# A change to a kernel

A Trainium2 kernel in raw Bass. Each change is traced through the code before it is run; then its result is given, and at the end why.

## The inputs

From the reference program:

~~~python
kernel_name = 'mk_adaln_ffn_d2_seqx_r4_7b47c7'
~~~

The reference program's inputs, by name, type and shape:

~~~text
x: float32 [16, 256, 256]
fside_16xSxS_0: float32 [16, 256, 256]
cond_64: float32 [16, 64]
mask_BxS_bk0: bool [16, 256]
L0_cond_g_in: float32 [256]
L0_cond_null_attn_bias: float32 [16]
L0_cond_Wq: float32 [256, 1024]
L0_cond_Wkv: float32 [256, 128]
L0_cond_Wo: float32 [1024, 256]
L0_cond_g_out: float32 [256]
L0_ffn_router_w: float32 [8, 256]
L0_ffn_W1: float32 [8, 256, 1024]
L0_ffn_b1: float32 [8, 1024]
L0_ffn_W2: float32 [8, 1024, 256]
L0_ffn_b2: float32 [8, 256]
L1_cond_wt: float32 [8, 256]
L1_cond_wg: float32 [8, 64]
L1_cond_w_gate: float32 [8, 256, 128]
L1_cond_w_up: float32 [8, 256, 128]
L1_cond_w_down: float32 [8, 128, 256]
L1_cond_sw_gate: float32 [256, 256]
L1_cond_sw_up: float32 [256, 256]
L1_cond_sw_down: float32 [256, 256]
L1_ffn_gate_w: float32 [8, 256]
L1_ffn_gate_b: float32 [8]
L1_ffn_expert_w: float32 [8, 256, 256]
L1_ffn_expert_b: float32 [8, 256]
~~~

## The kernel

This version passes the check below. Parts that the changes do not touch are left out, as marked.

~~~python
import numpy as np
def kernel_body(
    nc, x, side, cond_t, null_kv, mask, g_in, null_bias, wq, wkv, wo, router_t,
    w1, b1, w2, b2, wt_t, wg_t, moe_gate, moe_up, moe_down, sw_gate, sw_up, sw_down,
    gate_w_t, gate_b, expert_w_t, expert_b, g_out, out,
):
    from contextlib import ExitStack
    import concourse.bass as bass
    from concourse import mybir
    F32 = mybir.dt.float32
    BF16 = mybir.dt.bfloat16
    F16 = mybir.dt.float16
# ... lines 13 to 17 left out
    P = 128
    B, S, D = 16, 256, 256
    KD = D // P
# ... lines 21 to 23 left out
    H, DH = 16, 64
    INNER = H * DH
    NPAIR = H // 2
# ... lines 27 to 30 left out
    QL = S // 4
    KEY0 = S - QL
    LW = QL + 1
    NTW = B // 2
# ... lines 35 to 38 left out
    TILES_L = (B * QL + E0 + E0 * (P - 1)) // P
# ... lines 40 to 51 left out
    with ctx:
        def sb(name, shape, dt=F32):
            return ctx.enter_context(nc.sbuf_tensor(name, shape, dt))
        def sem(name):
            return ctx.enter_context(nc.semaphore(name))
        psum = ctx.enter_context(nc.psum_tensor("psum", [P, 8, 512], F32))
        bank = [psum[:, k, :] for k in range(8)]
# ... lines 59 to 64 left out
            def take(self, *shape, rows=P):
                n = int(np.prod(shape))
                ap = self.base[0:rows, self.at:self.at + n]
                self.at += n
                assert self.at <= self.base.shape[1], self.at
                if len(shape) == 2:
                    ap = ap.rearrange("p (a b) -> p a b", b=shape[1])
                if len(shape) == 3:
                    ap = ap.rearrange("p (a b c) -> p a b c", b=shape[1], c=shape[2])
                return ap
        ident = sb("ident", [P, P])
        ones = sb("ones", [P, P])
        before = sb("before", [P, P])
# ... lines 78 to 96 left out
        A = Arena(arena)
        wq_s = A.take(KD, INNER)
        wkv_r = A.take(KD, 2 * DH)
        wk_s = A.take(KD, P)
        wv_s = A.take(KD, DH)
        wo_s = A.take(NPAIR, D)
# ... lines 103 to 106 left out
        L = Arena(arena)
        L.at = A.at
# ... lines 109 to 111 left out
        q_t = A.take(NPAIR, S)
        k_t = A.take(1 + S)
        v_s = A.take(NB, DH)
        v_last = A.take(NB, DH)
        null_v = A.take(DH)
# ... lines 117 to 122 left out
        p_last = A.take(NB, 2, NPAIR)
        nmax = A.take(NSIM, 2)
        psum_row = A.take(NPR, 2)
        rinv = A.take(NPR, 2)
        at_t = A.take(NPAIR, S)
        mask_u8 = A.take(B * S // 4, rows=1).bitcast(U8)
        bias_l = L.take(NPAIR, LW)
        x_l = L.take(NTW, D)
        o_l = L.take(NTW + 1, D)
        h_l = L.take(NTW + 1, D)
        xn_l = L.take(D)
# ... lines 134 to 140 stand in the diff
        at_l = L.take(NPAIR, P)
        at_null = L.take(P)
        nm_l = [L.take(NPAIR) for _ in range(2)]
        rs_l = [L.take(NPAIR) for _ in range(2)]
        st_l = L.take(NTW + 1, 6)
        mv_l = L.take(NTW + 1, 2)
        rstd_l = L.take(NTW + 1)
        ht_l = tokens[:, 0:NTW + 1, :]
        pen_u8 = L.take(B * QL // 4).bitcast(U8)
        pen_l = L.take(B, QL)
        bias_p = [L.take(NPAIR, LW) for _ in range(2)]
# ... lines 152 to 189 left out
        slot = sb("slot", [P, NC])
# ... lines 191 to 260 left out
        assert E0 * NF * D + Z.at >= L.at
# ... lines 262 to 356 left out
        both = Q.take(E1, NC)
# ... lines 358 to 381 left out
        h_late = nc.dram_tensor("h_late", [1 + B * QL, D], F32, kind="Internal").ap()
# ... lines 383 to 389 left out
        ld_bias = sem("ld_bias")
# ... lines 391 to 406 left out
        x_ps = sem("x_ps")
        x_ev = sem("x_ev")
        k_ps = sem("k_ps")
        k_ev = sem("k_ev")
        q_ps = sem("q_ps")
        q_ev = sem("q_ev")
        v_ps = sem("v_ps")
        v_ev = sem("v_ev")
# ... lines 415 to 512 left out
        l_sub, l_e, l_p, l_t, l_tc, l_pv = simmed, exped, normed, turned, pt_ev, pv
        l_ac, l_oc, l_ht, l_htc, l_lg, late_qk = at_ev, o_ev, h_ps, h_ev, lg_ps, scores
# ... lines 515 to 555 left out
        def _(sp):
# ... lines 557 to 574 left out
            for t in range(2):
                sp.dma_start(x_l[t * QL:(t + 1) * QL, :, :], late_x[t, KEY0:S, :, :]).then_inc(ld_x[0], 16)
            for dst, src in (
                (gin[:, :], g_in), (wkv_r, wkv.rearrange("(k p) n -> p k n", p=P)),
                (wq_s, wq.rearrange("(k p) n -> p k n", p=P)), (nb_bc[:, :], null_bias.partition_broadcast(P)),
                (nk_col[0:DH, :], null_kv[0:1, :].rearrange("a d -> d a")),
                (nk_col[DH:P, :], null_kv[0:1, :].rearrange("a d -> d a")),
                (nv_col[0:DH, :], null_kv[1:2, :].rearrange("a d -> d a")),
                (nv_col[DH:P, :], null_kv[1:2, :].rearrange("a d -> d a")),
# ... lines 584 to 587 left out
            with sp.If(general):
# ... lines 589 to 594 left out
                sp.dma_start(null_v[0:1, :], null_kv[1:2, :]).then_inc(ld_bias, 16)
                sp.dma_start(bias[:, :, 1:W0], side[:, 0:P, 0:P].rearrange("h q k -> q h k")).then_inc(ld_bias, 16)
                sp.dma_start(bias[:, :, W0 + 1:SW], side[:, P:S, :].rearrange("h q k -> q h k")).then_inc(ld_bias, 16)
                sp.dma_start(wo_s, wo.rearrange("(j p) n -> p j n", p=P)).then_inc(ld_wo, 16)
                sp.dma_start(big_w[:, :], w1).then_inc(ld_w1, 16)
                sp.wait_ge(o_ps, B)
                sp.dma_start(w2_s, w2.rearrange("p (e k d) -> p e k d", e=E0, k=NF)).then_inc(ld_w2, 16)
                with sp.Fori(0, NC // 4) as r:
                    for u in range(4):
                        sp.wait_ge(hnorm, 4 * r + u + 1)
                        sp.dma_start(h_dram[bass.ds((4 * r + u) * P, P), :], h_n[u]).then_inc(h_st[u], 16)
                load_x()
            with sp.Else():
                for t in range(2):
# ... lines 609 to 615 stand in the diff
                sp.dma_start(big_w[:, :], w1).then_inc(ld_w1, 16)
                sp.wait_ge(hnorm, NTW + 1)
                sp.dma_start(h_late[0:1, :], h_l[0:1, NTW, :]).then_inc(l_hs, 16)
                sp.dma_start(h_late[1:, :].rearrange("(c p) d -> p c d", p=P), h_l[:, 0:NTW, :]).then_inc(l_hs, 16)
                sp.wait_ge(l_ht, (NTW + 2) // 2)
                sp.wait_ge(l_hs, 32)
                sp.dma_start(w2_s, w2.rearrange("p (e k d) -> p e k d", e=E0, k=NF)).then_inc(ld_w2, 16)
                sp.wait_ge(l_lg, 1)
                load_x()
            sp.wait_ge(table, 1)
            sp.wait_ge(got[0], 16)
# ... lines 627 to 634 left out
            def store_tiles(tiles, rows, late):
# ... lines 636 to 639 left out
                with sp.Fori(0, E0 // 2 if late else (tiles - 1) // 2) as r:
# ... lines 641 to 661 left out
            for k in range(KD):
                for half, src in enumerate((moe_gate, moe_up)):
# ... lines 664 to 674 left out
            with sp.Fori(0, TILES2 // RT) as r:
# ... lines 676 to 688 left out
            with sp.If(more_gates(sp)):
                with sp.Fori(0, B) as b:
# ... lines 691 to 696 left out
        def _(pool):
            pool.memset(ident[:, :], 0.0).then_inc(const, 1)
# ... lines 699 to 706 left out
            pool.affine_select(out=ident[:, :], in_=ident[:, :], compare_op=ALU.not_equal, fill=1.0, base=0,
# ... lines 708 to 724 left out
            with pool.If(general):
# ... lines 726 to 730 left out
                pool.memset(e_first[0:1, 0:1], 1.0).then_inc(gconst, 1)
                pool.memset(slot[:, :], 1.0).then_inc(slots, 1)
                pool.iota(token_i[:, :], [[P, NC]], base=0, channel_multiplier=1).then_inc(slots, 1)
                pool.memset(reserved[:, :], 0.0).then_inc(slots, 2)
                pool.wait_ge(ld_bias, 48)
                for c0 in (1, W0 + 1 + P):
                    pool.affine_select(out=bias[:, :, c0:c0 + P], in_=bias[:, :, c0:c0 + P], compare_op=ALU.is_ge, fill=-BIG,
                                       base=0, pattern=[[0, H], [-1, P]], channel_multiplier=1).then_inc(gconst, 1)
                pool.wait_ge(gsetup, NGSETUP)
                pool.sem_inc(gconst, 1)
                with pool.Fori(0, B) as b:
# ... lines 742 to 748 stand in the diff
                        pool.wait_ge(gconst, 1)
                    rows = bias_l[t * QL:(t + 1) * QL, :, 0:QL]
                    pool.affine_select(out=rows, in_=rows, compare_op=ALU.is_ge, fill=-BIG, base=0,
                                       pattern=[[0, NPAIR], [-1, QL]], channel_multiplier=1).then_inc(gconst, 1)
                pool.wait_ge(gconst, 2)
                pool.iota(token_i[:, 0:NTW], [[P, NTW]], base=1, channel_multiplier=1).then_inc(slots, 1)
                pool.wait_ge(slots, 1)
                for t in range(2):
                    pool.iota(seq_i[t * QL:(t + 1) * QL, :], [[2 * KEY0, NTW]], base=(t + 1) * KEY0, channel_multiplier=0).then_inc(slots, 1)
                pool.wait_ge(slots, 3)
                pool.iota(row_i[:, :], [[KEY0, B]], base=-CAPACITY, channel_multiplier=1).then_inc(slots, 1)
                pool.wait_ge(gsetup, 5)
                for t in range(2):
                    pool.tensor_copy(bias_p[t][:, :, QL], bias_l[:, :, QL]).then_inc(slots, 1)
                pool.wait_ge(slots, 6)
                def masked_bias(c, first):
                    for t in range(2):
                        if not first:
                            hold(pool, l_sub, 2 * c - 1 + t)
                        pool.tensor_tensor(bias_p[t][:, :, 0:QL], bias_l[:, :, 0:QL],
                                           pen_l[:, bass.ds(2 * c + t, 1), :].broadcast_to([P, NPAIR, QL]), ALU.add).then_inc(l_bp, 1)
                masked_bias(0, True)
                with pool.Fori(1, NTW) as c:
# ... lines 772 to 798 left out
            def expert_rows(rows, first):
                for i in range(first, NC):
                    c = UNIT_CHUNKS[i]
                    if i >= first + NU:
                        pool.wait_ge(a_x1, i - NU + 1)
                    gather_rows(yg[i % NU], rows, pos_i[:, c:c + 1], a_got[i % NU // 4])
                    if first:
# ... lines 806 to 812 left out
            with pool.Fori(SH_X // 2, SH_T // 2) as r:
# ... lines 814 to 840 left out
        def _(pe):
            pe.sem_inc(g_ps, 2)
            b_s, b_t, b_pv, b_a, b_b = bank[0:2], bank[2:4], bank[4:6], bank[6], bank[7]
            def project_x(b, first):
                pe.wait_ge(xnorm, b + 1)
                if not first:
                    pe.wait_ge(o_ev, b)
                for k in range(KD):
                    for n in range(NB):
                        mm = pe.transpose(b_a[:, k * S + n * P:k * S + (n + 1) * P], xn[:, n, k * P:(k + 1) * P], ident[:, :])
                mm.then_inc(x_ps, 1)
                pe.wait_ge(x_ev, b + 1)
                if not first:
                    pe.wait_ge(v_ev, b)
                for k in range(KD):
                    mm = pe.matmul(b_b[:, 0:S], wk_s[:, k, :], xn_t[:, k, 1:1 + S], start=k == 0, stop=k == KD - 1)
                mm.then_inc(k_ps, 1)
                for j in range(4):
                    bk = (b_a, b_b)[j % 2]
                    if j == 1:
                        pe.wait_ge(k_ev, b + 1)
                    if j >= 2:
                        pe.wait_ge(q_ev, 4 * b + j - 1)
                    for i in range(2):
                        for k in range(KD):
                            c = (2 * j + i) * P
                            mm = pe.matmul(bk[:, i * S:(i + 1) * S], wq_s[:, k, c:c + P], xn_t[:, k, 1:1 + S],
                                           start=k == 0, stop=k == KD - 1)
                    mm.then_inc(q_ps, 1)
            def project_v(b):
                pe.wait_ge(q_ev, 4 * b + 4)
                for n in range(NB):
                    o = b_b[:, S + n * DH:S + (n + 1) * DH]
# ... lines 874 to 877 left out
                for n in range(NB):
                    o = b_b[96:P, S + P + n * DH:S + P + (n + 1) * DH]
# ... lines 880 to 882 left out
            def qk(b, s):
                g, bk = b * H + s, b_s[s % 2]
                half = slice(DH * (s % 2), DH * (s % 2) + DH)
                if s == 0:
                    pe.wait_ge(q_ev, 4 * b + 4)
                    pe.wait_ge(k_ev, b + 1)
# ... lines 889 to 895 left out
            def turn(b, s):
# ... lines 897 to 899 left out
                for n, c0 in enumerate((0, W0, W0 + P)):
                    mm = pe.transpose(bk[:, n * P:(n + 1) * P], pn[:, s % NPN, c0:c0 + P], ident[:, :])
                mm.then_inc(turned, 1)
            def weigh(b, s):
                g, j = b * H + s, s // 2
                pe.wait_ge(pt_ev, g + 1 + T_FREE)
                if s == 0:
                    pe.wait_ge(v_ev, b + 1)
                if s % 4 == 0:
                    pe.wait_ge(at_ev, 4 * b + s // 4 + 1)
                o = b_pv[(s // 4) % 2][DH * (s % 2):DH * (s % 2) + DH, (j % 2) * S:(j % 2) * S + S]
                pe.matmul(o, v_s[:, 0, :], p_t[:, s % NPT, 0:S], start=True, stop=False)
                pe.matmul(o[:, P:S], v_s[:, 1, :], p_t[:, s % NPT, S:S + P], start=False, stop=True).then_inc(pv, 1)
            def last_keys(b):
                pe.wait_ge(normed, (b + 1) * H + NPR)
                pe.wait_ge(pt_ev, (b + 1) * H - 1 + T_FREE)
                for n in range(NB):
                    for hf in range(2):
                        mm = pe.matmul(b_t[0][DH * hf:DH * hf + DH, n * NPAIR:(n + 1) * NPAIR], v_last[96:P, n, :],
                                       p_last[96:P, n, hf, :], start=True, stop=True)
                mm.then_inc(last_ps, 1)
            def project_o(b):
                pe.wait_ge(at_done, b + 1)
                for n in range(NB):
                    for j in range(NPAIR):
                        mm = pe.matmul(b_a[:, n * D:(n + 1) * D], at_t[:, j, n * P:(n + 1) * P], wo_s[:, j, :],
                                       start=j == 0, stop=j == NPAIR - 1)
# ... lines 927 to 945 left out
            def turn_late_x(c):
                pe.wait_ge(xnorm, c + 1)
                for k in range(KD):
                    mm = pe.transpose(bank[7][:, k * P:(k + 1) * P], xn_l[:, k * P:(k + 1) * P], ident[:, :])
                mm.then_inc(x_ps, 1)
            def project_late_kv(c):
                pe.wait_ge(x_ev, c + 1)
                for k in range(KD):
                    pe.matmul(bank[7][:, 2 * P:3 * P], wk_s[:, k, :], xt_l[:, k, :], start=k == 0, stop=k == KD - 1)
                for t in range(2):
                    for k in range(KD):
# ... lines 957 to 969 stand in the diff
                        half, m, to = slice(u * DH, (u + 1) * DH), j // 2, slice(j % 2 * QL, (j % 2 + 1) * QL)
                        mm = pe.matmul(bank[2 * t + u][to, m * LW:(m + 1) * LW], q_l[half, j, t * QL:(t + 1) * QL],
                                       k_l[half, t, :], start=True, stop=True)
# ... lines 973 to 1018 stand in the diff
                for c in range(NC):
                    if c % (NC // 2) == 0:
                        pe.wait_ge(cpart, 2 * r + 1 + c // (NC // 2))
                    mm = pe.matmul(bank[6][:, 0:w], one_b, cmp_s[:, c * w:(c + 1) * w], start=c == 0, stop=c == NC - 1)
                mm.then_inc(csum, 1)
            def search_and_table():
                with pe.Fori(0, NSTEP // 3) as r:
                    for u in range(3):
                        count(3 * r + u)
                pe.wait_ge(cpart, 2 * NSTEP + 1)
                pe.matmul(bank[6][:, 0:E0], ones[:, :], part, start=True, stop=True).then_inc(csum, 1)
                for n, what in enumerate((tie, above)):
# ... lines 1031 to 1040 left out
            def late_rank_and_table():
                pe.wait_ge(l_in, 1)
                for c in range(NTW):
                    mm = pe.transpose(bank[c // 4][:, c % 4 * P:(c % 4 + 1) * P], key_l[:, c:c + 1].broadcast_to([P, P]), ident[:, :])
# ... lines 1045 to 1047 left out
                for t in range(2):
                    mm = pe.matmul(bank[2 + t][:, 0:NTW], ones[t * QL:(t + 1) * QL, :], like_null[t * QL:(t + 1) * QL, :], start=True, stop=True)
# ... lines 1050 to 1067 left out
            def rows_in(i, u, turn_no):
                hold(pe, got[u], 16 * turn_no + 16)
                pe.wait_ge(g_ev, i)
                for k in range(KD):
                    mm = pe.transpose(bank[0][:, k * P:(k + 1) * P], gath[u][:, k * P:(k + 1) * P], ident[:, :])
# ... lines 1073 to 1082 left out
            def turn_up(j, u):
# ... lines 1084 to 1086 left out
                for f in range(NF):
                    mm = pe.transpose(bank[3 + f // 4][:, (f % 4) * P:(f % 4 + 1) * P], act1[u][:, f * P:(f + 1) * P], ident[:, :])
# ... lines 1089 to 1097 left out
            def experts(tiles):
# ... lines 1099 to 1108 left out
                with pe.Fori(0, (tiles - 1) // 2) as r:
# ... lines 1110 to 1119 left out
            with pe.If(general):
# ... lines 1121 to 1130 left out
                with pe.Fori(0, B - 1) as b:
# ... lines 1132 to 1134 left out
                with pe.Fori(0, NC // 4) as r:
                    for half in range(2):
                        for u in (2 * half, 2 * half + 1):
# ... lines 1138 to 1140 left out
                            for k in range(KD):
                                mm = pe.transpose(bank[u % 2][:, k * P:(k + 1) * P], h_n[u][:, k * P:(k + 1) * P], ident[:, :])
                            mm.then_inc(h_ps, 1)
                        for u in (2 * half, 2 * half + 1):
                            c = 4 * r + u
                            pe.wait_ge(h_ev, c + 1 + 2)
                            for k in range(KD):
                                mm = pe.matmul(bank[7][:, bass.ds(c * E0, E0)], h_t[u % 2][:, k, :], router_g[:, k, 0:E0],
                                               start=k == 0, stop=k == KD - 1)
                            mm.then_inc(lg_ps, 1)
                search_and_table()
                experts(TILES)
            with pe.Else():
                pe.wait_ge(setup, NSETUP)
# ... lines 1155 to 1169 stand in the diff
                for c in range(NTW + 1):
                    pe.wait_ge(hnorm, c + 1)
                    if c == 0:
                        pe.wait_ge(l_oc, NTW + 1)
                    for k in range(KD):
                        mm = pe.transpose(bank[c // 2][:, (c % 2 * KD + k) * P:(c % 2 * KD + k + 1) * P], h_l[:, c, k * P:(k + 1) * P],
                                          ident[:, :])
                    if c % 2 or c == NTW:
                        mm.then_inc(l_ht, 1)
                for g in range(NTW // 2):
                    pe.wait_ge(l_htc, g + 1)
# ... lines 1181 to 1188 left out
                for n in range(2):
                    mm = pe.transpose(bank[5][:, n * P:(n + 1) * P], lgt_s[:, n * P:(n + 1) * P], ident[:, :])
# ... lines 1191 to 1193 left out
            def turn_x1(v):
# ... lines 1195 to 1197 left out
                for k in range(KD):
                    for n, c in enumerate(unit(v)[1]):
                        mm = pe.transpose(bank[3 * (v % 2)][:, k * S + n * P:k * S + (n + 1) * P], x2[:, c, k * P:(k + 1) * P], ident[:, :])
# ... lines 1201 to 1209 left out
            def shared_up(b, q, first):
                if not first:
                    pe.wait_ge(a_lk, 3 * (2 * b - 1 + q))
                for half, w in enumerate((sg_s, su_s)):
# ... lines 1214 to 1273 left out
            def choice_in(i, u, turn_no):
# ... lines 1275 to 1277 left out
                for k in range(KD):
                    mm = pe.transpose(bank[0][:, k * P:(k + 1) * P], c_gath[u][:, k * P:(k + 1) * P], ident[:, :])
# ... lines 1280 to 1288 left out
            def choice_turn(i, u):
# ... lines 1290 to 1292 left out
                pe.transpose(bank[1][:, 0:M1], c_mid[u], ident[:, :]).then_inc(c_mt, 1)
# ... lines 1294 to 1315 left out
            with pe.Fori(1, TILES2 // GT) as r:
# ... lines 1317 to 1322 left out
            def turn_z(b, u):
# ... lines 1324 to 1326 left out
                for k in range(KD):
                    for n in range(NB):
                        mm = pe.transpose(bank[0][:, k * S + n * P:k * S + (n + 1) * P], z_s[u][:, n, k * P:(k + 1) * P], ident[:, :])
# ... lines 1330 to 1377 left out
            with pe.Fori(1, B // RT) as r:
# ... lines 1379 to 1382 left out
            def every_expert(b, first):
                pe.wait_ge(d_back, 16 * b + 16)
                for e in range(E2):
                    if not first or e >= 2:
# ... lines 1387 to 1393 left out
            with pe.If(more_gates(pe)):
                every_expert(0, True)
                with pe.Fori(1, B) as b:
                    every_expert(b, False)
        @block.scalar
        def _(act):
            act.sem_inc(t_eva, 1)
            b_a, b_b = bank[6], bank[7]
            def copies(b):
                act.wait_ge(x_ps, b + 1)
                act.copy(xn_t[:, :, 1:1 + S], b_a.rearrange("p (k t) -> p k t", k=KD)).then_inc(x_ev, 1)
                act.wait_ge(k_ps, b + 1)
                act.copy(k_t[:, 1:1 + S], b_b[:, 0:S]).then_inc(k_ev, 1)
                for j in range(4):
                    act.wait_ge(q_ps, 4 * b + j + 1)
                    act.copy(q_t[:, 2 * j:2 * j + 2, :], (b_a, b_b)[j % 2].rearrange("p (a t) -> p a t", a=2)).then_inc(q_ev, 1)
            def attend(b, more):
                for s in range(H):
                    g = b * H + s
                    act.wait_ge(normed, g + 1)
                    act.wait_ge(simmed, g + 1 + S_FREE)
                    for n, (c0, c1) in enumerate(((0, W0), (W0, SW))):
                        a = act.activation(pr[:, s % NPR, c0:c1], sim[:, s % NSIM, c0:c1], ACT.Exp,
                                           bias=nmax[:, s % NSIM, n:n + 1], scale=-1.0,
                                           accum_out=psum_row[:, s % NPR, n:n + 1])
                    a.then_inc(exped, 1)
                if more:
# ... lines 1421 to 1453 stand in the diff
            with act.If(general):
                act.sem_inc(exped, NSIM)
                act.sem_inc(o_ev, 1)
                act.sem_inc(h_ev, 2)
                act.wait_ge(xvar, 1)
                act.activation(rstd[:, :], xmv[:, :, 1], ACT.Sqrt, bias=eps_col[:, 0:1]).then_inc(xsd, 1)
                act.wait_ge(setup, NSETUP)
                copies(0)
                with act.Fori(0, B - 1) as b:
                    attend(b, True)
                attend(B - 1, False)
                act.wait_ge(ovar, 1)
                act.activation(r_rstd, omv[:, :, 1], ACT.Sqrt, bias=eps_col[:, 0:1]).then_inc(osd, 1)
                with act.Fori(0, NC // 4) as r:
                    for u in range(4):
                        c = 4 * r + u
                        act.wait_ge(lg_ps, c + 1)
                        act.wait_ge(h_ps, c + 1 + 4)
                        act.copy(h_t[u % 2], bank[u % 2][:, 0:D].rearrange("p (k t) -> p k t", k=KD)).then_inc(h_ev, 1)
                act.wait_ge(lsub, 1)
                act.activation(ex, ex, ACT.Exp).then_inc(lexp, 1)
# ... lines 1475 to 1487 stand in the diff
                act.copy(o_l[:, NTW, :], bank[1][:, 0:D]).then_inc(l_oc, 1)
                act.wait_ge(o_ps, NTW + 1)
                act.copy(o_l[:, NTW - 1, :], bank[0][:, 0:D]).then_inc(l_oc, 1)
                act.wait_ge(ovar, 1)
                act.activation(rstd_l, mv_l[:, :, 1], ACT.Sqrt, bias=eps_col[:, 0:1]).then_inc(osd, 1)
                act.activation(act_warm[:, :], eps_col[:, :], ACT.Exp)
                act.copy(iota_l, iota_f[:, :].unsqueeze(2).broadcast_to([P, P, NTW])).then_inc(l_rep, 1)
                for m in range((NTW + 2) // 2):
                    n = min(2, NTW + 1 - 2 * m)
                    act.wait_ge(l_ht, m + 1)
                    act.copy(ht_l[:, 2 * m:2 * m + n, :], bank[m][:, 0:n * D].rearrange("p (c d) -> p c d", c=n)).then_inc(l_htc, 1)
                act.wait_ge(lt_ps, 1)
                act.copy(lgt_s, bank[6][:, 0:2 * P]).then_inc(lt_ev, 1)
                act.wait_ge(lsub, 1)
                act.activation(lex_l, lex_l, ACT.Exp).then_inc(lexp, 1)
            act.wait_ge(ld_b, 32)
            act.wait_ge(table, 1)
            def up_copy(i, u):
                act.wait_ge(up_ps, i + 1)
                act.copy(act1[u].rearrange("p (a f) -> p a f", a=2), psum[:, 1:3, :]).then_inc(up_ev, 1)
# ... lines 1508 to 1514 left out
            def experts(tiles):
                up_copy(0, 0)
                with act.Fori(0, (tiles - 1) // 2) as r:
# ... lines 1518 to 1528 left out
            def copy_x1(v):
                act.wait_ge(a_t, v + 1)
                act.copy(p_s[:, unit(v)[0], :], bank[3 * (v % 2)].rearrange("p (k t) -> p k t", k=KD)).then_inc(a_tc, 1)
            def copy_shared(b):
                act.wait_ge(a_d, b + 1)
                act.copy(p_s[:, unit(b)[0], :], bank[6].rearrange("p (n d) -> p n d", n=NB)).then_inc(a_dc, 1)
            def copy_up(b, q):
# ... lines 1536 to 1541 left out
                act.copy(gu[q][:, S:], up[:, S:]).then_inc(a_lk, 1)
# ... lines 1543 to 1560 left out
            act.copy(iota_rep, iota_f[:, :].unsqueeze(2).broadcast_to([P, P, NTC])).then_inc(rep_ok, 1)
            act.wait_ge(lsub, 2)
            act.activation(gex, gex, ACT.Exp, scale=0.5).then_inc(lexp, 1)
# ... lines 1564 to 1566 left out
            def choice_step(i, u, turn_no):
                static = isinstance(i, int)
                if not static or i < TILES2:
                    act.wait_ge(c_g, i + 1)
                    act.copy(c_gt[u], bank[0][:, 0:D].rearrange("p (k t) -> p k t", k=KD)).then_inc(c_gc, 1)
                if not static or 4 <= i:
# ... lines 1573 to 1576 left out
                    act.copy(c_y[w], bank[5][:, 0:D]).then_inc(c_yc, 1)
                if not static or 1 <= i < TILES2 + 1:
                    v = (u - 1) % RT
                    act.wait_ge(c_up, i)
                    act.copy(c_leak[v], bank[2 + v][:, 0:M1]).then_inc(c_lk, 1)
            for i in range(3 * RT):
                choice_step(i, i % RT, i // RT)
            with act.Fori(3, TILES2 // RT) as r:
# ... lines 1585 to 1595 left out
            def gates(b, u):
                act.wait_ge(d_sub, b + 1)
                act.activation(fdiff[u], ftop[u][:, 1:2], ACT.Tanh, bias=ftop[u][:, 0:1], scale=-1.0)
                act.copy(flogs[:, bass.ds(b, 1), :].rearrange("p a e -> p (a e)"), flog[u]).then_inc(d_exp, 1)
# ... lines 1600 to 1618 left out
            with act.Fori(1, B // RT) as r:
# ... lines 1620 to 1623 left out
            def every_expert(b, first):
                for e in range(E2):
                    act.wait_ge(d_e, 2 * B + E2 * b + e + 1)
                    if not first or e >= 2:
                        act.wait_ge(f_r, E2 * b + e - 1)
                    act.activation(ge[e % 2].rearrange("p n d -> p (n d)"), bank[2 + e % 2], ACT.Gelu).then_inc(d_ge, 1)
            with act.If(more_gates(act)):
                act.wait_ge(d_ch, 11)
                act.activation(flower, flower, ACT.Exp, scale=2.0).then_inc(d_exp, 1)
                every_expert(0, True)
                with act.Fori(1, B) as b:
                    every_expert(b, False)
        @block.vector
        def _(dve):
# ... lines 1638 to 1645 left out
            def scale_weights():
# ... lines 1647 to 1650 left out
                for k in range(KD):
                    dve.tensor_scalar(wq_s[:, k, :], wq_s[:, k, :], gin[:, k:k + 1], DH ** -0.5, ALU.mult, ALU.mult).then_inc(setup, 1)
                    for half in range(2):
                        dve.tensor_scalar(wk_s[:, k, half * DH:(half + 1) * DH], wkv_r[:, k, 0:DH], gin[:, k:k + 1], None,
                                          ALU.mult)
                    dve.tensor_scalar(wv_s[:, k, :], wkv_r[:, k, DH:], gin[:, k:k + 1], None, ALU.mult).then_inc(setup, 1)
                    dve.tensor_scalar(router_g[:, k, 0:E0], router[:, k, :], gout[:, k:k + 1], None, ALU.mult).then_inc(setup, 1)
            def general_setup():
# ... lines 1659 to 1668 left out
                dve.wait_ge(ld_bias, 48)
# ... lines 1670 to 1679 left out
            def normalise_x(b, first):
                if not first:
                    dve.wait_ge(x_ps, b)
# ... lines 1683 to 1687 left out
            def copy_v(b):
                dve.wait_ge(v_ps, b + 1)
                dve.tensor_copy(v_last[96:P, :, :], b_b[96:P, S + P:2 * S].rearrange("p (n d) -> p n d", n=NB))
                dve.tensor_copy(v_s[:, :, :], b_b[:, S:S + P].rearrange("p (n d) -> p n d", n=NB)).then_inc(v_ev, 1)
            def biased(b, s):
# ... lines 1693 to 1695 left out
                for n, (c0, c1) in enumerate(((0, W0), (W0, SW))):
# ... lines 1697 to 1712 left out
            def attend(b, more):
# ... lines 1714 to 1722 left out
                        normalise_x(b + 1, False)
                invert(b, H - 1)
                copy_pt(b, H - 2)
                copy_pt(b, H - 1)
                copy_at(b, 3)
                dve.wait_ge(last_ps, b + 2)
                dve.wait_ge(at_ev, 4 * b + 4 + PV_FREE)
                dve.tensor_tensor(at_t[:, :, P - 1:S:P], at_t[:, :, P - 1:S:P],
                                  b_t[0][:, 0:NB * NPAIR].rearrange("p (n j) -> p j n", n=NB), ALU.add).then_inc(at_done, 1)
                if more:
                    copy_v(b + 1)
            def normalise_late(c):
                row = x_l[:, bass.ds(c, 1), :].rearrange("p a d -> p (a d)")
                dve.tensor_scalar(xn_l, row, mv_l[:, bass.ds(c, 1), 0], rstd_l[:, bass.ds(c, 1)], ALU.subtract, ALU.mult).then_inc(xnorm, 1)
            def late_keys(c):
                dve.wait_ge(k_ps, c + 1)
                dve.tensor_copy(k_l[:, :, 0:QL], bank[7][:, 2 * P:3 * P].rearrange("p (t s) -> p t s", t=2)).then_inc(k_ev, 1)
            def attend_late(c, first, last):
                at = [0]
                def llink(ins):
                    at[0] += 1
                    ins.then_inc(gch0, 1)
                    hold(dve, gch0, LDV0 + LDV * c + at[0])
                def biased_late(t):
                    hold(dve, late_qk, 2 * c + t + 1)
                    hold(dve, l_bp, 2 * c + t + 1)
                    llink(dve.tensor_tensor(sim_l[t].rearrange("p (a j) w -> p a j w", a=2),
                                            psum[:, 2 * t:2 * t + 2, 0:4 * LW].rearrange("p a (j w) -> p a j w", w=LW),
                                            bias_p[t].rearrange("p (a j) w -> p a j w", a=2), ALU.add))
                    llink(dve.tensor_reduce(nm_l[t], sim_l[t], AXX, ALU.max))
                    dve.tensor_tensor(sim_l[t], sim_l[t], nm_l[t].unsqueeze(2).broadcast_to([P, NPAIR, LW]),
                                      ALU.subtract).then_inc(l_sub, 1)
                def probs(t):
                    hold(dve, l_e, 2 * c + t + 1)
                    llink(dve.tensor_reduce(rs_l[t], ex_l[t], AXX, ALU.add))
                    llink(dve.reciprocal(rs_l[t], rs_l[t]))
                    dve.tensor_tensor(ex_l[t], ex_l[t], rs_l[t].unsqueeze(2).broadcast_to([P, NPAIR, LW]),
                                      ALU.mult).then_inc(l_p, 1)
                if not last:
                    hold(dve, x_ps, c + 1)
                    normalise_late(c + 1)
# ... lines 1764 to 1776 stand in the diff
            def late_attention():
                dve.wait_ge(ld_x[0], 32)
                for c in range(NTW):
                    st = dve.bn_stats(st_l[:, c, :], x_l[:, c, :])
                st.then_inc(gch0, 1)
                dve.wait_ge(gch0, 1)
                for c in range(NTW):
                    st = dve.bn_aggr(mv_l[:, c, :], st_l[:, c, :])
                st.then_inc(xvar, 1)
                scale_weights()
                for t in range(2):
                    dve.tensor_copy(bias_l[t * DH:(t + 1) * DH, :, QL].rearrange("p (u m) -> p u m", u=2),
                                    nb_bc[t * DH:(t + 1) * DH, :].rearrange("p (m t u) -> p t u m", t=2, u=2)[:, t, :, :]).then_inc(gsetup, 1)
                dve.tensor_copy(k_l[:, :, QL], nk_col[:, 0:1].broadcast_to([P, 2])).then_inc(gsetup, 1)
                dve.tensor_scalar(at_null, ones[:, :], nv_col[:, 0:1], None, ALU.mult).then_inc(gsetup, 1)
                dve.wait_ge(l_pen, 16)
                dve.tensor_scalar(pen_l, pen_u8.rearrange("p (b k) -> p b k", b=B), BIG, -BIG, ALU.mult, ALU.add).then_inc(gsetup, 1)
                dve.wait_ge(xsd, 1)
                dve.reciprocal(rstd_l[:, 0:NTW], rstd_l[:, 0:NTW]).then_inc(gch0, 1)
                dve.wait_ge(gch0, 2)
                normalise_late(0)
                late_keys(0)
                dve.wait_ge(gconst, 2)
                dve.wait_ge(gsetup, 5)
                attend_late(0, True, False)
                with dve.Fori(1, NTW - 1) as c:
                    attend_late(c, False, False)
                attend_late(NTW - 1, False, True)
                end = LDV0 + LDV * NTW
                for k, c in enumerate((NTW, NTW - 1)):
                    dve.wait_ge(l_oc, NTW + k)
                    st = dve.bn_stats(st_l[:, c, :], o_l[:, c, :])
                st.then_inc(gch0, 1)
                dve.wait_ge(gch0, end + 1)
                for c in range(NTW + 1):
                    st = dve.bn_aggr(mv_l[:, c, :], st_l[:, c, :])
# ... lines 1813 to 1827 left out
            def general_routing():
# ... lines 1829 to 1846 left out
                def search():
# ... lines 1848 to 1868 left out
                    with dve.Fori(0, NSTEP // 3) as r:
# ... lines 1870 to 1895 left out
                link(dve.tensor_tensor(above, fin, slot[:, :].unsqueeze(1).broadcast_to(bt), ALU.mult))
                dve.sem_inc(tie_in, 1)
                link(dve.tensor_tensor(token_s[:, :], token_i[:, :], slot[:, :], ALU.mult))
# ... lines 1899 to 1908 left out
                link(dve.scalar_tensor_tensor(rank, rank, reserved[:, 0:1], slot[:, :].unsqueeze(1).broadcast_to(bt), ALU.add, ALU.mult))
# ... lines 1910 to 1925 left out
                def fill_table(blocks):
                    for m, cols in enumerate(blocks):
# ... lines 1928 to 1944 left out
            def late_routing():
                b9, b8 = [P, NTW + 1, E0], [P, NTW, E0]
                rows = psum[:, 0:2, :].rearrange("p a f -> p (a f)")
# ... lines 1948 to 2045 left out
                for t in range(2):
                    dve.tensor_copy(odd[P - QL:P, :, t], pos_l[t * QL:(t + 1) * QL, :])
# ... lines 2048 to 2061 left out
                link(dve.tensor_scalar(odd[0:QL, :, :], in_odd[0:QL, :].rearrange("p (c t) -> p c t", t=2), float(P), None, ALU.mult))
# ... lines 2063 to 2092 left out
            def experts(tiles, late):
                scale_rows(0)
                dve.wait_ge(ld_b, 32)
                with dve.Fori(0, E0 // 2 if late else (tiles - 1) // 2) as r:
# ... lines 2097 to 2117 left out
            with dve.If(general):
# ... lines 2119 to 2124 left out
                with dve.Fori(0, B - 1) as b:
# ... lines 2126 to 2139 left out
                with dve.Fori(0, NC // 4) as r:
# ... lines 2141 to 2166 left out
            def add_rows(i, first):
                c = UNIT_CHUNKS[i]
                if i % 4 == 0:
                    dve.wait_ge(a_got[i % NU // 4], 64 * ((i - first) // NU + 1))
                dve.tensor_tensor(x2[:, c, :], x2[:, c, :], yg[i % NU], ALU.add).then_inc(a_x1, 1)
            def rows_and_products(first):
                for b in range(SH_X):
                    shared_products(dve, b, b % 2)
                    for i in range(NU + 4 * b, NU + 4 * b + 4):
                        add_rows(i, first)
# ... lines 2177 to 2215 left out
            for k, m in enumerate((m1, m2)):
# ... lines 2217 to 2228 left out
            for k, oh_k in enumerate((oh1, oh2)):
# ... lines 2230 to 2281 left out
            with dve.Fori(2, TILES2 // RT) as r:
# ... lines 2283 to 2328 left out
            def gated_step(b, u, turn_no):
# ... lines 2330 to 2333 left out
                for first, then, times in ((chain, sums, 3), (sums, chain, 1), (outs, outs, 2), (sums, sums, 1)):
                    for _ in range(times):
                        next(first, None)
# ... lines 2337 to 2366 left out
            with dve.Fori(1, B // RT) as r:
# ... lines 2368 to 2373 left out
            def every_expert(b, first):
                for e in range(E2):
                    hold(dve, d_ge, 2 * B + E2 * b + e + 1)
                    if e == 0 and not first:
# ... lines 2378 to 2386 left out
            with dve.If(more_gates(dve)):
# ... lines 2388 to 2398 left out
                with dve.Fori(1, B) as b:
                    every_expert(b, False)
def kernel(**inputs):
# ... lines 2402 to 2407 left out
    laid = {
# ... lines 2409 to 2411 left out
        "null_kv": i["cond_64"][0:2],
# ... lines 2413 to 2440 left out
~~~

## The check

Each version is built for the chip and then run in the instruction-level simulator with its race detector on. The run must end, and the outputs must be finite and agree with the reference within bounds. A version can fail by a data race, a semaphore race, a deadlock, NaN or inf, wrong values, a read of memory that it has not written, or a refusal by the build. The simulator fills memory that was never written with NaN and refuses most reads of bytes that still belong to an earlier tile.

## Change 1, to the kernel above

~~~diff
--- before.py
+++ after.py
@@ -134,7 +134,7 @@
         xt_l = L.take(KD, P)
         q_l = L.take(NPAIR, P)
         k_l = L.take(2, LW)
-        v_l = L.take(2, DH)
+        v_l = L.take(4, DH)
         sim_l = [L.take(NPAIR, LW) for _ in range(2)]
         ex_l = [L.take(NPAIR, LW) for _ in range(2)]
         pt_l = [L.take(NPAIR * P) for _ in range(2)]
@@ -609,7 +609,8 @@
                     rows = slice(t * QL, (t + 1) * QL)
                     for u in range(2):
                         sp.dma_start(bias_l[rows, u * NPAIR // 2:(u + 1) * NPAIR // 2, 0:QL], late_side[t, u, KEY0:S, :, KEY0:S]).then_inc(ld_bias, 16)
-                    sp.dma_start(v_l[QL:LW, t, :], null_kv[1:2, :]).then_inc(ld_bias, 16)
+                    for u in range(2):
+                        sp.dma_start(v_l[QL:LW, 2 * t + u, :], null_kv[1:2, :]).then_inc(ld_bias, 16)
                 sp.dma_start(pen_u8.rearrange("p (b k) -> p b k", b=B),
                              mask.rearrange("a (b s) -> (a b) s", s=S)[:, KEY0:S].partition_broadcast(P)).then_inc(l_pen, 16)
                 sp.dma_start(wo_s, wo.rearrange("(j p) n -> p j n", p=P)).then_inc(ld_wo, 16)
@@ -742,7 +743,7 @@
                     for s in range(H):
                         norm_head(b, s)
             with pool.Else():
-                pool.wait_ge(ld_bias, 96)
+                pool.wait_ge(ld_bias, 128)
                 pool.wait_ge(const, NCONST)
                 for t in range(2):
                     if t:
@@ -957,13 +958,15 @@
                         mm = pe.matmul(bank[7][0:QL, 3 * P + t * DH:3 * P + (t + 1) * DH], xt_l[:, k, t * QL:(t + 1) * QL],
                                        wv_s[:, k, :], start=k == 0, stop=k == KD - 1)
                 mm.then_inc(k_ps, 1)
-            def project_late_q(c):
-                for j in range(NPAIR):
-                    for k in range(KD):
-                        mm = pe.matmul(bank[j // 4][:, (j % 4) * P:(j % 4 + 1) * P], wq_s[:, k, j * P:(j + 1) * P], xt_l[:, k, :],
-                                       start=k == 0, stop=k == KD - 1)
-                    if j % 4 == 3:
-                        mm.then_inc(q_ps, 1)
+            def project_late_q(c, first):
+                for a in (1, 0):
+                    if a == 0 and not first:
+                        pe.wait_ge(l_oc, c - 1)
+                    for j in range(4 * a, 4 * a + 4):
+                        for k in range(KD):
+                            mm = pe.matmul(bank[a][:, (j % 4) * P:(j % 4 + 1) * P], wq_s[:, k, j * P:(j + 1) * P], xt_l[:, k, :],
+                                           start=k == 0, stop=k == KD - 1)
+                    mm.then_inc(q_ps, 1)
             def late_scores(c, t):
                 for j in range(NPAIR):
                     for u in range(2):
@@ -973,46 +976,44 @@
                 mm.then_inc(late_qk, 1)
             def turn_late(t):
                 for j in range(NPAIR):
-                    mm = pe.transpose(bank[4 + j // 4][0:LW, (j % 4) * P:(j % 4 + 1) * P], ex_l[t][:, j, :], ident[:, :])
+                    mm = pe.transpose(bank[4 - 2 * t + j // 4][0:LW, (j % 4) * P:(j % 4 + 1) * P], ex_l[t][:, j, :], ident[:, :])
                 mm.then_inc(l_t, 1)
-            def weigh_late(t):
+            def weigh_late(slot, t):
+                v = v_l[0:LW, 2 * t + slot, :]
                 for u in range(2):
-                    mm = pe.matmul(bank[6][u * DH:(u + 1) * DH, :].rearrange("p (j q) -> p j q", q=QL), v_l[0:LW, t, :],
+                    mm = pe.matmul(bank[6][u * DH:(u + 1) * DH, :].rearrange("p (j q) -> p j q", q=QL), v,
                                    pt_l[t][0:LW, u * NPAIR * QL:(u + 1) * NPAIR * QL].rearrange("p (j q) -> p j q", q=QL), start=True, stop=True)
                 mm.then_inc(l_pv, 1)
             def project_late_o(bk, lhs):
                 for j in range(NPAIR):
                     mm = pe.matmul(bk[:, 0:D], lhs(j), wo_s[:, j, :], start=j == 0, stop=j == NPAIR - 1)
                 mm.then_inc(o_ps, 1)
-            def attend_late(c, first, last):
+            def attend_late(c, slot, first, last):
                 hold(pe, q_ev, 2 * c + 2)
                 hold(pe, k_ev, c + 1)
                 late_scores(c, 0)
+                if not last:
+                    turn_late_x(c + 1)
                 if not first:
                     pe.wait_ge(l_tc, 2 * c)
                     pe.wait_ge(l_ac, 2 * c - 1)
-                    weigh_late(1)
+                    weigh_late(1 - slot, 1)
                 late_scores(c, 1)
+                pe.wait_ge(v_ev, c + 1)
                 if not last:
-                    pe.wait_ge(v_ev, c + 1)
-                    turn_late_x(c + 1)
+                    project_late_kv(c + 1)
                 pe.wait_ge(l_sub, 2 * c + 1)
                 if not first:
                     pe.wait_ge(l_ac, 2 * c)
                     project_late_o(bank[0], lambda j: at_l[:, j, :])
                 if not last:
-                    project_late_kv(c + 1)
+                    project_late_q(c + 1, first)
                 pe.wait_ge(l_p, 2 * c + 1)
                 turn_late(0)
-                pe.wait_ge(l_tc, 2 * c + 1)
-                pe.wait_ge(v_ev, c + 1)
-                weigh_late(0)
-                if not last:
-                    if not first:
-                        pe.wait_ge(l_oc, c)
-                    project_late_q(c + 1)
                 pe.wait_ge(l_p, 2 * c + 2)
                 turn_late(1)
+                pe.wait_ge(l_tc, 2 * c + 1)
+                weigh_late(slot, 0)
             cols = E0 * NC
             def count(r):
                 w = NCAND * E0
@@ -1155,15 +1156,16 @@
                 pe.wait_ge(gsetup, 5)
                 turn_late_x(0)
                 project_late_kv(0)
-                project_late_q(0)
-                attend_late(0, True, False)
+                project_late_q(0, True)
+                attend_late(0, 0, True, False)
                 pe.wait_ge(ld_wo, 16)
-                with pe.Fori(1, NTW - 1) as c:
-                    attend_late(c, False, False)
-                attend_late(NTW - 1, False, True)
+                with pe.Fori(0, (NTW - 2) // 2) as r:
+                    for u in range(2):
+                        attend_late(2 * r + u + 1, (u + 1) % 2, False, False)
+                attend_late(NTW - 1, (NTW - 1) % 2, False, True)
                 pe.wait_ge(l_tc, 2 * NTW)
                 pe.wait_ge(l_ac, 2 * NTW - 1)
-                weigh_late(1)
+                weigh_late((NTW - 1) % 2, 1)
                 project_late_o(bank[1], lambda j: at_null)
                 pe.wait_ge(l_ac, 2 * NTW)
                 project_late_o(bank[0], lambda j: at_l[:, j, :])
@@ -1421,33 +1423,36 @@
                     copies(b + 1)
                 hold(act, o_ps, b + 1)
                 act.copy(tokens[:, bass.ds(b * NB, NB), :], b_a.rearrange("p (n d) -> p n d", n=NB)).then_inc(o_ev, 1)
-            def attend_late(c, first, last):
+            def late_rows(c):
+                act.wait_ge(x_ps, c + 1)
+                act.copy(xt_l, bank[7][:, 0:D].rearrange("p (k t) -> p k t", k=KD)).then_inc(x_ev, 1)
+            def late_values(c, slot):
+                act.wait_ge(k_ps, c + 1)
+                act.copy(v_l[0:QL, slot::2, :], bank[7][0:QL, 3 * P:4 * P].rearrange("p (t d) -> p t d", t=2)).then_inc(v_ev, 1)
+            def attend_late(c, slot, first, last):
+                if not last:
+                    late_rows(c + 1)
                 if not first:
                     act.wait_ge(l_pv, 2 * c)
                     act.copy(at_l[:, :, QL:P], bank[6].rearrange("p (j q) -> p j q", q=QL)).then_inc(l_ac, 1)
-                act.wait_ge(k_ev, c + 1)
-                act.copy(v_l[0:QL, :, :], bank[7][0:QL, 3 * P:4 * P].rearrange("p (t d) -> p t d", t=2)).then_inc(v_ev, 1)
-                act.wait_ge(l_sub, 2 * c + 1)
-                act.activation(ex_l[0], sim_l[0], ACT.Exp).then_inc(l_e, 1)
                 if not last:
-                    act.wait_ge(x_ps, c + 2)
-                    act.copy(xt_l, bank[7][:, 0:D].rearrange("p (k t) -> p k t", k=KD)).then_inc(x_ev, 1)
-                act.wait_ge(l_sub, 2 * c + 2)
-                act.activation(ex_l[1], sim_l[1], ACT.Exp).then_inc(l_e, 1)
+                    late_values(c + 1, 1 - slot)
+                for t in range(2):
+                    act.wait_ge(l_sub, 2 * c + 1 + t)
+                    act.activation(ex_l[t], sim_l[t], ACT.Exp).then_inc(l_e, 1)
                 if not first:
                     act.wait_ge(o_ps, c)
                     act.copy(o_l[:, bass.ds(c - 1, 1), :].rearrange("p a d -> p (a d)"), bank[0][:, 0:D]).then_inc(l_oc, 1)
-                act.wait_ge(l_t, 2 * c + 1)
-                act.copy(pt_l[0][0:LW, :].rearrange("p (a t) -> p a t", a=2), psum[0:LW, 4:6, :]).then_inc(l_tc, 1)
+                if not last:
+                    late_queries(c + 1)
+                for t in range(2):
+                    act.wait_ge(l_t, 2 * c + 1 + t)
+                    act.copy(pt_l[t][0:LW, :].rearrange("p (a t) -> p a t", a=2), psum[0:LW, 4 - 2 * t:6 - 2 * t, :]).then_inc(l_tc, 1)
                 act.wait_ge(l_pv, 2 * c + 1)
                 act.copy(at_l[:, :, 0:QL], bank[6].rearrange("p (j q) -> p j q", q=QL)).then_inc(l_ac, 1)
-                if not last:
-                    late_queries(c + 1)
-                act.wait_ge(l_t, 2 * c + 2)
-                act.copy(pt_l[1][0:LW, :].rearrange("p (a t) -> p a t", a=2), psum[0:LW, 4:6, :]).then_inc(l_tc, 1)
             def late_queries(c):
-                for a in range(2):
-                    act.wait_ge(q_ps, 2 * c + a + 1)
+                for n, a in enumerate((1, 0)):
+                    act.wait_ge(q_ps, 2 * c + n + 1)
                     act.copy(q_l[:, 4 * a:4 * a + 4, :], bank[a].rearrange("p (j t) -> p j t", j=4)).then_inc(q_ev, 1)
             act.wait_ge(const, NCONST)
             general = branch(act)
@@ -1475,13 +1480,14 @@
             with act.Else():
                 act.wait_ge(xvar, 1)
                 act.activation(rstd_l[:, 0:NTW], mv_l[:, 0:NTW, 1], ACT.Sqrt, bias=eps_col[:, 0:1]).then_inc(xsd, 1)
-                act.wait_ge(x_ps, 1)
-                act.copy(xt_l, bank[7][:, 0:D].rearrange("p (k t) -> p k t", k=KD)).then_inc(x_ev, 1)
+                late_rows(0)
+                late_values(0, 0)
                 late_queries(0)
-                attend_late(0, True, False)
-                with act.Fori(1, NTW - 1) as c:
-                    attend_late(c, False, False)
-                attend_late(NTW - 1, False, True)
+                attend_late(0, 0, True, False)
+                with act.Fori(0, (NTW - 2) // 2) as r:
+                    for u in range(2):
+                        attend_late(2 * r + u + 1, (u + 1) % 2, False, False)
+                attend_late(NTW - 1, (NTW - 1) % 2, False, True)
                 act.wait_ge(l_pv, 2 * NTW)
                 act.copy(at_l[:, :, QL:P], bank[6].rearrange("p (j q) -> p j q", q=QL)).then_inc(l_ac, 1)
                 act.wait_ge(o_ps, NTW)
@@ -1764,13 +1770,13 @@
                 biased_late(0)
                 biased_late(1)
                 probs(0)
+                probs(1)
+                if not last:
+                    late_keys(c + 1)
                 if not first:
                     hold(dve, l_oc, c)
                     dve.bn_stats(st_l[:, bass.ds(c - 1, 1), :].rearrange("p a s -> p (a s)"),
                                  o_l[:, bass.ds(c - 1, 1), :].rearrange("p a d -> p (a d)"))
-                probs(1)
-                if not last:
-                    late_keys(c + 1)
                 assert at[0] == LDV
             LDV = 8
             LDV0 = 2
~~~

### Trace

1. Hunks in order.
- `v_l` grows from 2 to 4 blocks of DH, with index `2*t+slot`.
- SP: the null row is loaded 4 times, so `ld_bias` gets 4 bias plus 4 null DMAs.
- Pool: the `ld_bias` wait goes from 96 to 128.
- PE `project_late_q`: bank 1 first, then bank 0 behind `l_oc >= c-1`.
- PE `turn_late`: t=0 writes banks 4,5 and t=1 now writes banks 2,3. `weigh_late` takes a slot.
- PE `attend_late` is reordered: `turn_late_x` (bank 7 columns 0:256) moves earlier, kv and q move earlier, `weigh_late(slot,0)` comes last.
- PE driver: unrolled by two, with slot = c%2.
- ACT: new `late_rows` and `late_values` (reads bank 7 columns 384:512 behind `k_ps`), new order, `late_queries` in the order 1,0.
- ACT driver: `late_values(0,0)` joins the prologue.
- DVE: `probs(1)` and `late_keys(c+1)` move ahead of `bn_stats`.

2. Counts. `ld_bias` is 2×(2+2)×16 = 128, which matches the wait. NTW=8, so Fori r=0..2 gives c=1..6, then c=7, with slots 1,0,1,0,1,0,1. All equal c%2. The arena layout `L` grows by 128 floats (512 B); the line with the size of the `arena` tensor is left out. Rows 0:64 of `v_l` slot s are written by `late_values`, and row 64 of all four blocks by DMA. The order DMA → pool `ld_bias` → `gconst` → DVE `wait_ge(gconst, 2)` → `l_p` → PE covers the first read in `weigh_late(0,0)`.

3. Bank 7 users.
- PE `turn_late_x` writes columns 0:256 and increments `x_ps`.
- PE `project_late_kv` writes columns 256:384 (K, partitions 0:128) and 384:512 (V, partitions 0:64), then increments `k_ps` once.
- ACT `late_rows` reads columns 0:256.
- ACT `late_values` reads `bank[7][0:QL, 3 * P:4 * P]`.
- DVE `late_keys` reads `bank[7][:, 2 * P:3 * P]`.

4. Are the two readers of the kv result ordered? The old ACT code had `act.wait_ge(k_ev, c + 1)` before the V copy, so the ACT read came after DVE's K copy had completed. The new `late_values` has `act.wait_ge(k_ps, c + 1)`, and DVE `late_keys` has `dve.wait_ge(k_ps, c + 1)`, the same count.
- Prologue, ACT: Sqrt (`xsd`), `late_rows(0)`, then wait for `k_ps >= 1`.
- Prologue, DVE: `normalise_late(0)`, then wait for `k_ps >= 1`.
- Neither engine has other work in between, so the single increment releases both together. Both read bank 7, and partitions 0:64 (quadrants 0 and 1) are shared.
- The Trainium skill, PSUM — Partial Sum Buffer, states that any two engines on one bank × quadrant collide. That includes a ScalarE read against a VectorE read at disjoint columns, and colliding readers mostly get wrong data.

The line that kept these two reads apart was removed, and nothing printed replaces it. This is a bank conflict at c=0.

5. Is the moved `turn_late_x(c+1)` ordered after the V read? The old code had `pe.wait_ge(v_ev, c + 1)` directly before it. The new one runs right after `late_scores(c, 0)`. At c=0 the PE holds `q_ev >= 2`, incremented by the `late_queries(0)` copies that follow `late_values(0,0)` on ACT. The same PSUM page states that the ScalarE queue is strict FIFO, but no completion signal of the V copy itself is waited for here. The columns differ; the later copies have completed, and with them the V copy ahead of them in ACT's queue. DVE's K read is covered by `hold(pe, k_ev, c + 1)`.

6. Steady state, c=1. PE `project_late_kv(2)` waits for `v_ev >= 2` and `x_ev >= 3`, and `k_ev >= 2` was held earlier, so the K and V regions are free. ACT `late_values(2,0)` waits for `k_ps >= 3` and precedes Exp(1,0) on ACT. DVE `late_keys(2)` follows `probs(1)`, which holds `l_e >= 4`. The chain runs through later ACT instructions, so the two reads are apart in time. Only the prologue pair has no link at all.

7. The `v_l` slots. `late_values(2,0)` overwrites blocks 0 and 2. Their last reader is `weigh_late(0,1)` in trip 1, issued before `project_late_kv(2)`, whose last matmul raises `k_ps`. The Trainium skill, TensorE: Matmul & The Clock Gate, states that matmuls start and end in program order. `weigh_late(1,0)` reads block 1 after `pe.wait_ge(v_ev, c + 1)`. The double buffer holds.

8. Banks 0 and 1.
- Trip c: `project_late_o` writes bank 0 after `l_sub >= 2c+1`, so DVE has finished reading the t=0 scores.
- `project_late_q(c+1)` writes bank 1 after the same wait.
- It writes bank 0 after `l_oc >= c`, the copy of output c-1. For c=1, `l_oc >= 1` comes from ACT trip 1 behind `o_ps >= 1`.
- `late_scores(c+1,0)` waits for `q_ev >= 2c+4`, so both q copies are done.
- `q_l` is overwritten only after `q_ps`, which follows both `late_scores(c,·)` in matmul order.

These are closed by the quoted waits.

9. Banks 2 to 5.
- `turn_late(1)` writes banks 2,3 after `l_p >= 2c+2`, which DVE raises after `biased_late(1)` has read them.
- `late_scores(c+1,1)` follows `pe.wait_ge(l_tc, 2 * c)` of that trip, value 2c+2, which is the copy out of banks 2,3.
- `turn_late(0)` in trip c+1 is covered by the same wait.
- `pt_l[t]` is rewritten after `l_t`, which is later in PE order than its reader.

10. Bank 6. `weigh_late(slot,0)` in trip c needs ACT's copy of the previous result, and `pe.wait_ge(l_ac, 2 * c)` came earlier in the trip. `weigh_late(1-slot,1)` waits for `l_ac >= 2c-1`. `at_l[:, :, 0:QL]` is rewritten after `l_pv >= 2c+1`, which is later than `project_late_o`.

11. Deadlock, trip 1.
- PE `turn_late_x(2)` needs `xnorm >= 3`, which DVE issues at the start of its trip.
- ACT `late_rows(2)` needs `x_ps >= 3`, then `l_pv >= 2`, then `k_ps >= 3`. PE supplies all three without needing Exp.
- ACT then runs Exp twice, the o copy (`o_ps >= 1`), and q copies bank 1 then bank 0. PE's `l_oc >= 1` is met before bank 0.
- DVE `late_keys(2)` raises `k_ev` to 3, for PE trip 2.
- The last trip skips these steps, and the tail waits `l_tc >= 16` and `l_ac >= 15` are reached.

No cycle appears.

12. `xn_l` reuse. The DVE condition is `hold(dve, x_ps, c + 1)` before `normalise_late(c+1)`, so transpose c has finished reading it. `xt_l` is rewritten after `x_ps >= c+2`, which is later in PE order than `project_late_q(c)`. The lines that define `branch`, which sets `general`, are left out, so which branch runs is not shown.

13. Weighing. Counts, slots and the other banks close. The fault met first is step 4: in the late-branch prologue, ACT's V copy and DVE's K copy read bank 7 in shared quadrants, released by the same `k_ps` increment with nothing ordering them. It is unordered on every schedule and ranks above the FIFO-only links of steps 5 and 6. The forecast is a PSUM bank conflict reported as a data race.

Verdict before the run: it fails with a data race (chance of passing: 27 in 100).

### Result

The version failed with a data race.

~~~text
PsumBankConflict: PSUM bank conflict (core 0): Activation READ(psum) and the earlier DVE READ(psum) both use PSUM bank 7, partitions 0-31, and nothing orders them: the earlier instruction is DVE instruction #38 and engine Activation is only synchronized with DVE instructions through #37.
Prior Instruction I-9079 : DVE TensorCopy wait:S[k_ps]>=1 out=[dt.float32@arena_set+13448:[[23216, 128], [65, 2], [1, 64]]] in=[dt.float32@psum_set+3840:[[4096, 128], [1, 128]]]  update:S[k_ev]++1
Current Instruction I-6670 : ACT TensorCopy wait:S[k_ps]>=1 out=[dt.float32@arena_set+13578:[[23216, 64], [128, 2], [1, 64]]] in=[dt.float32@psum_set+3968:[[4096, 64], [1, 128]]]  update:S[v_ev]++1
~~~

## Trying a fix

Step 4 found this fault. The message pairs DVE I-9079, the `late_keys(0)` read of bank 7, with ACT I-6670, the `late_values(0, 0)` read, both released by `k_ps` >= 1. This repair orders the pair; waiting on `k_ev` in ACT would deadlock before `Exp` in the trips, so DVE waits for `v_ev`.

~~~diff
--- before.py
+++ after.py
@@ -1742,5 +1742,5 @@
                 dve.tensor_scalar(xn_l, row, mv_l[:, bass.ds(c, 1), 0], rstd_l[:, bass.ds(c, 1)], ALU.subtract, ALU.mult).then_inc(xnorm, 1)
             def late_keys(c):
-                dve.wait_ge(k_ps, c + 1)
+                dve.wait_ge(v_ev, c + 1)
                 dve.tensor_copy(k_l[:, :, 0:QL], bank[7][:, 2 * P:3 * P].rearrange("p (t s) -> p t s", t=2)).then_inc(k_ev, 1)
             def attend_late(c, first, last):
~~~

`v_ev` >= c + 1 means that the V copy has finished, and that copy waited for `k_ps` >= c + 1, so DVE still follows the PE writes. In every trip `late_values(c + 1, 1 - slot)` precedes both `Exp` activations, so `probs(1)` before `late_keys(c + 1)` closes no cycle. The PE hold on `k_ev` now also covers the V read before `turn_late_x`. The remaining risk is a second fault in the reordered loop that the first one hid. Chance of passing: 87 in 100.

The patched version passed the check.

The run confirms that the `v_ev` wait orders the pair and that the loop still ends; the patched version was not run on a chip. It cures the fault. It gives up only the overlap of the two prologue copies: in the trips `probs(1)` already put the K copy behind the V copy. The forecast's "In every trip" is too wide: `if not last:` skips `late_values` in the last. `late_values(0, 0)` could instead have waited for the K copy.

## Why change 1 failed

The rule comes from the Trainium skill, PSUM — Partial Sum Buffer: two engines must not access one bank × quadrant at once, even for two reads of disjoint columns. That page reports a `PSUM_COLLISION` error and mostly wrong data for colliding readers, so a chip would be harmed too (not run). Before the change, `act.wait_ge(k_ev, c + 1)` held the V copy until the K copy had completed.

The trace in hindsight. Step 4 decided it, and it holds. The message names partitions 0-31, the first of the two shared quadrants. Step 12 left the branch open because the lines that define `branch` are left out; the message shows that the late branch is checked. Step 5's link from the V copy to `turn_late_x(c + 1)` no longer rests on `q_ev` and ACT's queue order alone: in the patched version the K copy waits for `v_ev`, and PE holds for `k_ev`. Step 5's remark that the columns differ is true but gives no protection, since disjoint columns of one bank × quadrant still collide. Step 6's link remains in the patched version, beside the direct wait.

To carry over. When a wait in front of a PSUM read is moved from another reader's semaphore to the producer's semaphore, list every engine that reads or writes that bank and check that each pair sharing a quadrant is still ordered. Check the prologue separately from the loop, since no later instruction may link the two there.
